# Opening of the attention stage: first block's normalisation shared between two engines, and the first QK projection's matmuls reordered

A Trainium2 kernel in raw Bass, reviewed for correctness before it was run.

## The reference

~~~python
import numpy as np
import jax
import jax.numpy as jnp
def _softmax(x, axis=-1):
    return jax.nn.softmax(x, axis=axis)
def _gelu(x):
    return jax.nn.gelu(x, approximate=True)
def _silu(x):
    return jax.nn.silu(x)
def _sigmoid(x):
    return jax.nn.sigmoid(x)
def _layernorm(x, axis=-1, eps=1e-05):
    m = jnp.mean(x, axis=axis, keepdims=True)
    v = jnp.var(x, axis=axis, keepdims=True)
    return (x - m) / jnp.sqrt(v + eps)
def _scatter_add(tgt, idx, src, axis=0):
    return tgt.at[idx].add(src)
def _segment_sum(src, seg, n):
    return jax.ops.segment_sum(src, seg, n)
kernel_name = 'mk_sandwich_d1_jaxref_r4_2019e7'
def setup_inputs(seed: int=0):
    np.random.seed(seed)
    _w = jnp.asarray
    def _L0_attn_setup():
        import math
        import jax, jax.numpy as jnp
        import numpy as np
        B, N, D_MODEL, H = (2, 1024, 512, 16)
        HEAD_DIM = D_MODEL // H
        CHUNK = 128
        def _slopes(n_heads):
            start = 2.0 ** (-2.0 ** (-(math.log2(n_heads) - 3)))
            return np.array([start ** (i + 1) for i in range(n_heads)], dtype=np.float32)
        def _lightning_attn(q, k, v):
            b, h, n, d = q.shape
            nc = n // CHUNK
            lam = jnp.exp(-jnp.asarray(_slopes(h)))
            pos = jnp.arange(CHUNK, dtype=jnp.float32)
            decay_q = lam[:, None] ** (pos + 1.0)
            decay_k = lam[:, None] ** (CHUNK - 1.0 - pos)
            diff = pos[:, None] - pos[None, :]
            causal = diff >= 0
            dmask = jnp.where(causal, lam[:, None, None] ** jnp.maximum(diff, 0.0), 0.0)
            lam_c = lam ** CHUNK
            def to_chunks(t):
                return t.reshape(b, h, nc, CHUNK, d).transpose(2, 0, 1, 3, 4)
            qc, kc, vc = (to_chunks(q), to_chunks(k), to_chunks(v))
            def step(S, inp):
                qb, kb, vb = inp
                inter = jnp.einsum('bhcd,bhde->bhce', qb * decay_q[None, :, :, None], S)
                scores = jnp.einsum('bhcd,bhed->bhce', qb, kb) * dmask[None]
                intra = jnp.einsum('bhce,bhed->bhcd', scores, vb)
                S_new = lam_c[None, :, None, None] * S + jnp.einsum('bhcd,bhce->bhde', kb * decay_k[None, :, :, None], vb)
                return (S_new, inter + intra)
            S0 = jnp.zeros((b, h, d, d), dtype=q.dtype)
            _, out = jax.lax.scan(step, S0, (qc, kc, vc))
            return out.transpose(1, 2, 0, 3, 4).reshape(b, h, n, d)
        key = jax.random.key(seed)
        kx, k1, k2, k3, k4 = jax.random.split(key, 5)
        scale = 1.0 / math.sqrt(D_MODEL)
        x = jax.random.normal(kx, (B, N, D_MODEL), dtype=jnp.float32)
        w_qkv = jax.random.normal(k1, (3 * D_MODEL, D_MODEL), dtype=jnp.float32) * scale
        b_qkv = jax.random.normal(k2, (3 * D_MODEL,), dtype=jnp.float32) * 0.01
        w_out = jax.random.normal(k3, (D_MODEL, D_MODEL), dtype=jnp.float32) * scale
        b_out = jax.random.normal(k4, (D_MODEL,), dtype=jnp.float32) * 0.01
        return {'x': x, 'w_qkv': w_qkv, 'b_qkv': b_qkv, 'w_out': w_out, 'b_out': b_out}
    _L0_attn_in = _L0_attn_setup()
    def _L0_ffn_setup():
        import jax, jax.numpy as jnp
        import numpy as np
        E = 8
        TOP_K = 2
        H = 512
        I_MOE = 352
        I_SH = 1408
        B, S = (2, 512)
        def _moe_forward(hidden_states, router_weight, gate_up_proj, down_proj, sh_gate_w, sh_up_w, sh_down_w, shared_gate_w):
            b, s, h = hidden_states.shape
            x = hidden_states.reshape(-1, h)
            shared = jnp.einsum('ti,hi->th', jax.nn.silu(x @ sh_gate_w.T) * (x @ sh_up_w.T), sh_down_w)
            logits = x @ router_weight.T
            probs = jax.nn.softmax(logits.astype(jnp.float32), axis=-1)
            top_v, top_i = jax.lax.top_k(probs, TOP_K)
            top_v = top_v / top_v.sum(axis=-1, keepdims=True)
            combine = (jax.nn.one_hot(top_i, E, dtype=top_v.dtype) * top_v[..., None]).sum(axis=1)
            out = jnp.zeros_like(x)
            for e in range(E):
                gu = x @ gate_up_proj[e].T
                gate, up = (gu[:, :I_MOE], gu[:, I_MOE:])
                cur = jax.nn.silu(gate) * up @ down_proj[e].T
                out = out + cur * combine[:, e:e + 1]
            out = out + jax.nn.sigmoid(x @ shared_gate_w.T) * shared
            return out.reshape(b, s, h)
        key = jax.random.key(seed)
        ks = jax.random.split(key, 8)
        scale = 0.02
        return {'hidden_states': jax.random.normal(ks[0], (B, S, H), dtype=jnp.float32), 'router_weight': jax.random.normal(ks[1], (E, H), dtype=jnp.float32) * scale, 'gate_up_proj': jax.random.normal(ks[2], (E, 2 * I_MOE, H), dtype=jnp.float32) * scale, 'down_proj': jax.random.normal(ks[3], (E, H, I_MOE), dtype=jnp.float32) * scale, 'sh_gate_w': jax.random.normal(ks[4], (I_SH, H), dtype=jnp.float32) * scale, 'sh_up_w': jax.random.normal(ks[5], (I_SH, H), dtype=jnp.float32) * scale, 'sh_down_w': jax.random.normal(ks[6], (H, I_SH), dtype=jnp.float32) * scale, 'shared_gate_w': jax.random.normal(ks[7], (1, H), dtype=jnp.float32) * scale}
    _L0_ffn_in = _L0_ffn_setup()
    _d = {'L0_attn_x': _L0_attn_in['x'], 'L0_attn_w_qkv': _L0_attn_in['w_qkv'], 'L0_attn_b_qkv': _L0_attn_in['b_qkv'], 'L0_attn_w_out': _L0_attn_in['w_out'], 'L0_attn_b_out': _L0_attn_in['b_out'], 'L0_ffn_router_weight': _L0_ffn_in['router_weight'], 'L0_ffn_gate_up_proj': _L0_ffn_in['gate_up_proj'], 'L0_ffn_down_proj': _L0_ffn_in['down_proj'], 'L0_ffn_sh_gate_w': _L0_ffn_in['sh_gate_w'], 'L0_ffn_sh_up_w': _L0_ffn_in['sh_up_w'], 'L0_ffn_sh_down_w': _L0_ffn_in['sh_down_w'], 'L0_ffn_shared_gate_w': _L0_ffn_in['shared_gate_w']}
    _x0 = _d['L0_attn_x']
    _d['L0_attn_x'] = jax.random.normal(jax.random.fold_in(jax.random.key(seed), 1), (4, 1024, 512), dtype=_x0.dtype)
    del _x0
    return _d
def reference(L0_attn_x, L0_attn_w_qkv, L0_attn_b_qkv, L0_attn_w_out, L0_attn_b_out, L0_ffn_router_weight, L0_ffn_gate_up_proj, L0_ffn_down_proj, L0_ffn_sh_gate_w, L0_ffn_sh_up_w, L0_ffn_sh_down_w, L0_ffn_shared_gate_w):
    def _L0_attn_ref(x, w_qkv, b_qkv, w_out, b_out):
        import math
        import jax, jax.numpy as jnp
        import numpy as np
        B, N, D_MODEL, H = (2, 1024, 512, 16)
        HEAD_DIM = D_MODEL // H
        CHUNK = 128
        def _slopes(n_heads):
            start = 2.0 ** (-2.0 ** (-(math.log2(n_heads) - 3)))
            return np.array([start ** (i + 1) for i in range(n_heads)], dtype=np.float32)
        def _lightning_attn(q, k, v):
            b, h, n, d = q.shape
            nc = n // CHUNK
            lam = jnp.exp(-jnp.asarray(_slopes(h)))
            pos = jnp.arange(CHUNK, dtype=jnp.float32)
            decay_q = lam[:, None] ** (pos + 1.0)
            decay_k = lam[:, None] ** (CHUNK - 1.0 - pos)
            diff = pos[:, None] - pos[None, :]
            causal = diff >= 0
            dmask = jnp.where(causal, lam[:, None, None] ** jnp.maximum(diff, 0.0), 0.0)
            lam_c = lam ** CHUNK
            def to_chunks(t):
                return t.reshape(b, h, nc, CHUNK, d).transpose(2, 0, 1, 3, 4)
            qc, kc, vc = (to_chunks(q), to_chunks(k), to_chunks(v))
            def step(S, inp):
                qb, kb, vb = inp
                inter = jnp.einsum('bhcd,bhde->bhce', qb * decay_q[None, :, :, None], S)
                scores = jnp.einsum('bhcd,bhed->bhce', qb, kb) * dmask[None]
                intra = jnp.einsum('bhce,bhed->bhcd', scores, vb)
                S_new = lam_c[None, :, None, None] * S + jnp.einsum('bhcd,bhce->bhde', kb * decay_k[None, :, :, None], vb)
                return (S_new, inter + intra)
            S0 = jnp.zeros((b, h, d, d), dtype=q.dtype)
            _, out = jax.lax.scan(step, S0, (qc, kc, vc))
            return out.transpose(1, 2, 0, 3, 4).reshape(b, h, n, d)
        b, n, dm = x.shape
        qkv = x @ w_qkv.T + b_qkv
        q, k, v = jnp.split(qkv, 3, axis=-1)
        def heads(t):
            return t.reshape(b, n, H, HEAD_DIM).transpose(0, 2, 1, 3)
        attn = _lightning_attn(heads(q), heads(k), heads(v))
        attn = attn.transpose(0, 2, 1, 3).reshape(b, n, dm)
        return attn @ w_out.T + b_out
    def _L0_ffn_ref(hidden_states, router_weight, gate_up_proj, down_proj, sh_gate_w, sh_up_w, sh_down_w, shared_gate_w):
        import jax, jax.numpy as jnp
        import numpy as np
        E = 8
        TOP_K = 2
        H = 512
        I_MOE = 352
        I_SH = 1408
        B, S = (2, 512)
        def _moe_forward(hidden_states, router_weight, gate_up_proj, down_proj, sh_gate_w, sh_up_w, sh_down_w, shared_gate_w):
            b, s, h = hidden_states.shape
            x = hidden_states.reshape(-1, h)
            shared = jnp.einsum('ti,hi->th', jax.nn.silu(x @ sh_gate_w.T) * (x @ sh_up_w.T), sh_down_w)
            logits = x @ router_weight.T
            probs = jax.nn.softmax(logits.astype(jnp.float32), axis=-1)
            top_v, top_i = jax.lax.top_k(probs, TOP_K)
            top_v = top_v / top_v.sum(axis=-1, keepdims=True)
            combine = (jax.nn.one_hot(top_i, E, dtype=top_v.dtype) * top_v[..., None]).sum(axis=1)
            out = jnp.zeros_like(x)
            for e in range(E):
                gu = x @ gate_up_proj[e].T
                gate, up = (gu[:, :I_MOE], gu[:, I_MOE:])
                cur = jax.nn.silu(gate) * up @ down_proj[e].T
                out = out + cur * combine[:, e:e + 1]
            out = out + jax.nn.sigmoid(x @ shared_gate_w.T) * shared
            return out.reshape(b, s, h)
        return _moe_forward(hidden_states, router_weight, gate_up_proj, down_proj, sh_gate_w, sh_up_w, sh_down_w, shared_gate_w)
    x = L0_attn_x
    x = x + _layernorm(_L0_attn_ref(_layernorm(x, axis=-1), L0_attn_w_qkv, L0_attn_b_qkv, L0_attn_w_out, L0_attn_b_out), axis=-1)
    x = x + _layernorm(_L0_ffn_ref(_layernorm(x, axis=-1), L0_ffn_router_weight, L0_ffn_gate_up_proj, L0_ffn_down_proj, L0_ffn_sh_gate_w, L0_ffn_sh_up_w, L0_ffn_sh_down_w, L0_ffn_shared_gate_w), axis=-1)
    return x
_drawn_inputs = setup_inputs
def setup_inputs(seed=0):
    import zlib
    import numpy as np
    out = dict(_drawn_inputs(seed))
    spreads = {}
    factors = {'L0_attn_b_out': 33.228}
    for name, (base, spread) in spreads.items():
        noise = np.random.default_rng([zlib.crc32(name.encode()), seed]).standard_normal(out[name].shape)
        drawn = base * np.exp(spread * noise) if base else spread * noise
        out[name] = jnp.asarray(drawn.astype(out[name].dtype))
    for name, factor in factors.items():
        out[name] = (out[name] * factor).astype(out[name].dtype)
    return out
~~~

## The kernel before

This version passed the check below.

Parts that the change does not touch are left out, as marked.

~~~python
import itertools
import math
from contextlib import ExitStack
import numpy as np
import concourse.bass as bass
from concourse import mybir
ALU = mybir.AluOpType
ACT = mybir.ActivationFunctionType
F32 = mybir.dt.float32
F32R = mybir.dt.float32r
I32 = mybir.dt.int32
AX = mybir.AxisListType
P = 128
D = 512
KT = D // P
HEADS, HD = 16, 32
GH = P // HD
G = HEADS // GH
TOK = 512
NC = TOK // P
NB = 8
SEQ = 1024
NCH = NB * NC
E, I_MOE, I_SH = 8, 352, 1408
NT = I_SH // P
NF = NB * NT
R = E + 1
EPS = 1e-5
RSQRT_GUESS = float(0x5F1FFFF9)
RSQRT_FIRST = (2.38924456, 0.703952253)
RSQRT_SCALE = (8 / 3 / RSQRT_FIRST[1]) ** 2
UNIT = 768
WGU, WDN = 2, 3
RAW = 3
NW = 16
WAS = 4
WAR = 2 * KT
RWW = KT * R
RWPAD = P - 2 * R
GT = 256
NG = (2 * NB * TOK + E * (GT - 1)) // GT
SUB = GT // P
SHORT = range(4, NG, 5)
FULL = NG - len(SHORT)
SUBS = [1 if g in SHORT else SUB for g in range(NG)]
GROUP = [g for g in range(NG) for s in range(SUBS[g])]
PART = [s for g in range(NG) for s in range(SUBS[g])]
FULLS = [sum(n == SUB for n in SUBS[:g]) for g in range(NG + 1)]
NJ = len(GROUP)
NZ = NG // 3
ZROWS = NG * GT // NZ
GU = 2 * I_MOE
DT = 3
DROWS = (P, P, I_MOE - 2 * P)
XG = 8
SPLITS_PER_STEP = 4
FW = 16
LEAD = 8
FINALS_FROM, FINALS_TO = 4, 4
LAST = (NB - 1) * NC
FINAL_GROUPS = [range(q, min(q + 2 * NC, LAST)) for q in range(0, LAST, 2 * NC)] + [range(LAST, NCH)]
FINAL_OF = {q: i for i, group in enumerate(FINAL_GROUPS) for q in group}
DX = D + 2
NY = 4
BEFORE = 7
INTERLEAVED = 62
BETWEEN_BLOCKS = 16
PERIOD, FILL_FROM = 44, 60
F_MOE = BEFORE * NT
PLACES = {
    "xin": (-31.52, -31.14, -18.03, -17.92,),
    "N1A": (-5.07,),
    "N1B": (-1.92,),
    "N1": (-1.67, 2.54, 2.87, 7.65,),
    "T1": (4.49, 5.52, 7.6, 8.12,),
    "wa": (3.51, 7.97, 8.26, 8.28, 8.94, 10.22, 10.68, 12.45, 13.8, 15.05, 16.73, 18.47, 23.22, 22.39, 22.92, 21.73,),
    "QK": (10.45, 10.56, 12.04, 13.66, 14.81, 14.95, 16.07, 16.43,),
    "xr": (27.13, 32.3, 42.61, 48.08,),
    "Z": (13.89, 15.32, 21.33, 22.5, 23.65, 23.78, 27.64, 27.9, 29.13, 29.3, 33.27, 35.14, 38.73, 42.29, 42.93, 45.06,),
    "QD": (21.59, 26.96, 34.86, 46,),
    "KT": (19.21, 29.28, 34.61, 46.53,),
    "S": (17.98, 20.2, 22.22, 22.51, 25.87, 26.54, 27.95, 29.25, 32.56, 33.09, 37.34, 37.62, 43.02, 43.07, 47.64, 47.81,),
    "V": (21.44, 22.15, 24.45, 25.52,),
    "IP": (24.98, 30.99, 40.28, 48.73,),
    "ST": (27.59, 31.41, 40.69, 50.1,),
    "OUT": (30.11, 35.5, 45.63, 50.81,),
    "LO": (36.01, 50.91,),
    "LN": (38.12, 53.23,),
    "L": (38.72, 53.49,),
    "LX": (40.86, 54.54,),
    "x1o": (42.87, 45.14, 55.25, 60.01,),
    "T2": (42.02, 45.02, 57.18, 57.65,),
    "xto": (59.66,),
    "R1": (58.72,),
    "R2": (59.18,),
    "SM1": (59.68,),
    "SM2": (59.95,),
# ... lines 98 to 106 left out
OPENING = {
    "xin": (0, 0, 0, 0,),
    "wa": (0.91, 5.64, 1.33, 2.02, 12.92, 5.69, 4.25, 0.87, 18.1, 18.24, 14.36, 14.78, 17.79, 17.58, 18.46, 27.17,),
    "W": (3.9, 4.16, 6.56, 7.48, 10.43, 10.13, 10.82, 11.73, 18.58, 15.76, 19.64, 18.78, 25.24, 22.84, 22.84, 25.06,),
    "ws": (16.22, 9.79, 17.24, 9.25, 19.16, 21.66, 28.21, 23.48, 32.67, 31.39, 31.98, 39.27, 40.36, 41.7, 40.49, 42.69,),
    "N1A": (1.77,),
    "N1B": (3,),
    "N1": (2.61, 3.16, 4.61, 5.61,),
    "T1": (4.47, 5.52, 6.47, 6.59,),
    "QK": (9.62, 10.15, 11.17, 11.76, 13.5, 13.85, 16.49, 17.47,),
    "Z": (14.25, 14.35, 21.42, 23.57, 25.91, 26.85, 27.4, 28.17, 33.5, 34.52, 36.12, 37.1, 38.82, 40.62, 42.64, 46.5,),
    "QD": (25.73, 32.4, 36.09, 45.43,),
    "KT": (19.8, 29.54, 35.59, 46.47,),
    "S": (20.27, 20.83, 24.93, 26.58, 27.18, 27.43, 28.76, 34.17, 36.17, 41.74, 41.74, 41.98, 43.66, 43.73, 45.6, 47.01,),
    "V": (20.83, 21.08, 21.93, 22.28,),
    "IP": (27.06, 34.62, 42.59, 48.34,),
    "ST": (27.81, 34.94, 43.77, 54.3,),
    "OUT": (32.69, 35.75, 45.82, 50.27,),
}
ARGS = {"Z": (NC, G), "S": (NC, G)}
def attention_offsets(a):
    s = []
    for kind, places in PLACES.items():
        if a == 0:
            places = OPENING.get(kind, places)
        if a == 0 and kind == "xto":
            continue
        shape = ARGS.get(kind, (len(places),) if len(places) > 1 else ())
        for args, at in zip(itertools.product(*(range(n) for n in shape)), places):
            s.append((at, (kind, a, *args)))
    if a == 0:
        for i in range(NZ):
            s.append((20 + 8 * (i // G) + i % G, ("zf", a, i)))
    return s
def split_here(n):
    return n < NT or F_MOE <= n < NF
def raw_turn(u):
    return u if u < 2 * NT else u - 2 * (F_MOE - NT)
def raw_unit(turn):
    return turn if turn < 2 * NT else turn + 2 * (F_MOE - NT)
def ffn_parts(n):
    first = [("GA", n)]
    second = [("UP", n), ("SI", n)]
    third = []
    f, t = divmod(n, NT)
    if n % F_MOE:
        first.insert(0, ("HH", n - 1))
        first.insert(1, ("HL", n - 1))
    for half, part in enumerate((first, second)):
        u = 2 * (n + 1) + half + RAW
        if u < 2 * NT or 2 * F_MOE <= u < 2 * NF:
            part.insert(0, ("raw", u))
        if split_here(n + 1):
            part.insert(0, ("SPL", n + 1, half))
    if n + 1 < NT:
        second.insert(1, ("wst", n + 1))
    if n % F_MOE:
        third += ffn_down(n - 1)
    if t == NT - 1 and n + 1 < F_MOE:
        second.append(("xti", f + 1))
    if NT <= n + WGU < F_MOE:
        second.append(("wl", n + WGU, 0))
    if NT <= n + WDN - 1 < F_MOE:
        third.append(("wl", n + WDN - 1, 1))
    return [first, second, third]
def ffn_last(n):
# ... lines 173 to 180 left out
def split_plan():
    queue = [(kind, g, n) for g in range(1, NG) for kind, count in (("WG", KT), ("WD", DT)) for n in range(count)]
    plan = []
    for j in range(NJ):
        step = []
        while queue:
            kind, g, n = queue[0]
            due = GROUP.index(g) - (kind == "WG") <= j
            if not due and (g > GROUP[j] + 1 or len(step) == SPLITS_PER_STEP):
                break
            step.append(queue.pop(0))
        plan.append(step)
    return plan
def moe_step(j):
# ... lines 195 to 197 left out
    def split():
        if splits:
            kind, g, n = splits.pop(0)
            out.append((kind, g, n))
            if kind == "WG" and n == KT - 1 and g + 2 < NG:
                out.append(("rgu", g + 2))
            if kind == "WD" and n == DT - 1 and g + 2 < NG:
                out.append(("rdn", g + 2))
    if live:
        out += [("GU", j, 0)]
    if j >= 2:
        out += [("MD", j - 2), ("yo", j - 2)]
        if j >= 4 and j - 4 + XG < NJ:
            out += [("xg", j - 4 + XG)]
    if j + 1 < NJ:
# ... lines 213 to 224 left out
SPLIT_PLAN = split_plan()
def final_chunk(q):
    return [("FX", q), ("fo", q)]
PASSES = {"T1": 2, "QK": 12, "V": 12, "KT": 2, "S": 4, "IP": 12, "ST": 4, "OUT": 12, "T2": 2, "R1": 12, "R2": 2, "RK": 1,
# ... lines 229 to 231 left out
def schedule():
# ... lines 233 to 237 left out
    given, filled, since = 0, 0, 0
    for at, piece in placed:
        if at >= FILL_FROM:
            if not given:
                seq += [("raw", u) for u in range(RAW)]
                for half in range(2):
                    seq += [("SPL", 0, half), ("raw", half + RAW)]
                seq += [("wst", 0)]
            aim = total * (at - FILL_FROM) / (placed[-1][0] - FILL_FROM)
            while filled < len(parts) and given + passes(parts[filled]) / 2 <= aim:
                if filled and filled % (3 * NT) == 0 and since < BETWEEN_BLOCKS:
                    break
                since = 0
# ... lines 251 to 258 left out
    for n in range(INTERLEAVED, F_MOE):
# ... lines 260 to 269 left out
        if k == 9:
            parts[2] += [("rdn", 2)]
        for i, p in enumerate(parts):
            seq += p
            stage = 3 * (n - INTERLEAVED) + i - 10
# ... lines 275 to 285 left out
    queue = []
    for i, group in enumerate(FINAL_GROUPS):
        if group[0] >= LAST:
            break
        for q in group:
            loads = [("fl", n) for n in range(LEAD + 1)] if q == 0 else [("fl", q + LEAD)] if q + LEAD < NCH else []
            queue += [loads + [("FA", q)]]
        queue += [[("FR", i)]] + [final_chunk(q) for q in group]
    queue[-1] += [("fx", c) for c in range(NC)]
    given = 0
    for i, part in enumerate(after):
        seq += [p for p in part if p[0] not in ("EV", "sho")]
        upto = max(0, (i - FINALS_FROM + 1) * len(queue) // (len(after) - FINALS_FROM - FINALS_TO))
        for p in queue[given:upto]:
            seq += p
        given = max(given, upto)
    for p in ffn_last(NF - 1):
        if p[0] not in ("EV", "sho"):
            seq += [p]
    for i, group in enumerate(FINAL_GROUPS):
        if group[0] >= LAST:
            seq += [("FA", q) for q in group] + [("FR", i)]
    for q in range(LAST, NCH):
        seq += [("FX", q), ("FY", q), ("fz", q)]
    return seq
PIECES = schedule()
PARTS = {"N1A": "V", "N1B": "V", "N1": "A", "W": "AV", "T1": "PAV", "QK": "PA", "V": "PV", "KT": "PV", "Z": "A", "QD": "V", "S": "PV",
         "IP": "PAV", "ST": "PV", "OUT": "PV", "LO": "V", "LN": "A", "L": "V", "LX": "A", "T2": "PAV", "R1": "PA", "R2": "PV",
         "SM1": "AV", "SM2": "V", "SM3": "V", "SM4": "V", "CM": "V", "RK": "PV", "PG": "V", "SP": "V",
         "SPL": "AV", "GA": "P", "UP": "P", "SI": "AV", "HH": "A", "HL": "V", "DN": "P", "EV": "A",
         "WG": "AV", "WD": "AV", "GU": "P", "HT": "PAV", "XT": "PAV", "MS": "AV", "MD": "PA",
         "FA": "V", "FR": "V", "FX": "A", "FY": "V",
         "zf": "G", "xin": "S", "xr": "S", "ws": "S", "x1o": "G", "xto": "G", "sc": "G", "sho": "G", "xg": "G", "rgu": "G", "rdn": "G",
         "wa": "S", "raw": "S", "wst": "S", "wl": "S", "xti": "S", "yo": "G", "fl": "S", "fx": "S", "fz": "S", "fo": "G"}
ORDER = {e: [p for p in PIECES if e in PARTS[p[0]]] for e in "PAVSG"}
PLACE = {e: {p: i + 1 for i, p in enumerate(ORDER[e])} for e in "PAV"}
BANKED = [p for p in ORDER["P"] if p[0] in
          ("T1", "QK", "V", "KT", "S", "IP", "ST", "OUT", "T2", "R1", "R2", "RK")]
ALONE = sum(p in BANKED for p in ORDER["P"][:ORDER["P"].index(("GA", 0))])
BANK = {p: i % 8 if i < ALONE else 6 + i % 2 for i, p in enumerate(BANKED)}
def bank_before(piece):
    i = BANKED.index(piece)
    return next((p for p in reversed(BANKED[:i]) if BANK[p] == BANK[piece]), None)
def last_alone(bank):
    return next(p for p in reversed(BANKED[:ALONE]) if BANK[p] == bank)
def done(engine, *piece):
    return PLACE[engine][piece]
R_THR = 0
R_LE = R_THR + 16
R_GIDX = R_LE + E * E
R_PCOL = R_GIDX + NG
R_CODE = R_PCOL + 1
R_TRI = R_CODE + NG
R_SUM = R_TRI + P
R_W = R_SUM + R
def build(nc, x, w_att, w_ffn, w_gu, w_dn, w_router, b_qk, b_v, b_out, t_mask, t_dq, t_dk, t_lam, t_blk, t_ident,
# ... lines 342 to 344 left out
    xt_d = nc.dram_tensor("xt_scratch", [NB, 2, P, KT * TOK], F32, kind="Internal").ap()
    acc_d = nc.dram_tensor("ffn_out", [NB * TOK + GT, D], F32, kind="Internal").ap()
    wfg_d = nc.dram_tensor("ffn_gate_up_split", [NT, P, 4 * D], F32, kind="Internal").ap()
    wfd_d = nc.dram_tensor("ffn_down_split", [NT, P, 2 * D], F32, kind="Internal").ap()
    ws_d = nc.dram_tensor("att_w_split", [NW, 2, P, D], F32, kind="Internal").ap()
    xs_d = nc.dram_tensor("x1_normed_by_expert", [NG * GT, DX], F32, kind="Internal").ap()
    wgu_d = w_gu.rearrange("e p n -> (e p) n")
    wdn_d = w_dn.rearrange("e p n -> (e p) n")
    with ExitStack() as ctx:
        def sb(name, shape, dt=F32, scope=ctx):
            return scope.enter_context(nc.sbuf_tensor(name, [P] + shape, dt))
        def sem(name):
            return ctx.enter_context(nc.semaphore(name))
# ... lines 358 to 477 left out
        ps = ctx.enter_context(nc.psum_tensor("banks", [P, 8, D], F32))
# ... lines 479 to 512 left out
        N_CONST, N_LATE = 3, 11
# ... lines 514 to 517 left out
        def pool_piece(pool, kind, *args):
# ... lines 519 to 534 left out
            elif kind == "xto":
                a, = args
                pool.wait_ge(v_piece, done("V", "T2", a, NC - 1))
                pool.dma_start(out=xt_d[a, 0], in_=xs_hi[:, :, :].rearrange("p k t -> p (k t)").bitcast(F32)).then_inc(xt_out, 16)
                pool.dma_start(out=xt_d[a, 1], in_=xs_lo[:, :, :].rearrange("p k t -> p (k t)").bitcast(F32)).then_inc(xt_out, 16)
# ... lines 540 to 615 left out
        def sp_piece(sp, kind, *args):
            if kind == "xin":
                a, c = args
                if a:
                    sp.wait_ge(p_piece, done("P", "T1", a - 1, c))
                sp.dma_start(out=xin[:, c, :], in_=x_d[a, c]).then_inc(x_in[c], 16)
            elif kind == "xr":
                a, c = args
                n = a * (NC // 2) + c // 2
                if n:
                    sp.wait_ge(x1_out[c % 2], 16 * n)
                    sp.wait_ge(a_piece, done("A", "LX", *divmod(n - 1, 2)))
                sp.dma_start(out=x1[:, c % 2, :], in_=x_d[a, c]).then_inc(xr_in[c % 2], 16)
            elif kind == "wa":
# ... lines 630 to 699 left out
            return 16 * (q // FW + 1)
        def three(pe, out_ap, l_hi, l_lo, r_hi, r_lo, start, stop):
            pe.matmul(out_ap, l_hi, r_hi, start=start, stop=False)
            pe.matmul(out_ap, l_hi, r_lo, start=False, stop=False)
            return pe.matmul(out_ap, l_lo, r_hi, start=False, stop=stop)
        def bank_of(piece):
            return ps[:, BANK[piece], :]
        def pe_evicted(pe, old):
            if "A" in PARTS[old[0]]:
                pe.wait_ge(a_piece, done("A", *old))
            if "V" in PARTS[old[0]]:
                pe.wait_ge(v_piece, done("V", *old))
        def pe_bank(pe, piece):
            old = bank_before(piece)
            if old:
                pe_evicted(pe, old)
            return bank_of(piece)
        def x1T(a):
            return (xs_hi, xs_lo) if a else (xt_hi, xt_lo)
        def pe_attention(pe, piece):
            kind, a, *args = piece
            b = pe_bank(pe, piece)
            if kind in ("T1", "T2"):
                c, = args
                pe.wait_ge(a_piece, done("A", "N1", a, c) if kind == "T1" else done("A", "LX", a, c // 2))
                normed = xn2[:, c, 0:D] if kind == "T2" else xin[:, c, :]
                for k in range(KT):
                    mm = pe.transpose(b[:, k * P:(k + 1) * P], normed[:, k * P:(k + 1) * P], ident[:, :])
            elif kind == "QK":
                m, = args
                if a:
                    pe.wait_ge(wa_in[m % WAS], w_landed(a, m))
                else:
                    pe.wait_ge(v_piece, done("V", "W", a, m))
                if m == 0:
                    pe.wait_ge(v_piece, done("V", "T1", a, NC - 1))
                for k in range(KT):
                    ks = slice(k * P, (k + 1) * P)
                    mm = three(pe, b, wa_hi[:, m % WAS, ks], wa_lo[:, m % WAS, ks], xa_hi[:, k, :], xa_lo[:, k, :],
                               k == 0, k == KT - 1)
            elif kind == "V":
                c, = args
                cs = slice(c * P, (c + 1) * P)
                if c == 0:
                    if a:
                        for k in range(KT):
                            pe.wait_ge(wa_in[k], w_landed(a, 8 + k))
                    else:
                        pe.wait_ge(v_piece, max(done("V", "W", a, 8 + k) for k in range(KT)))
                for k in range(KT):
                    mm = three(pe, b, xa_hi[:, k, cs], xa_lo[:, k, cs], wa_hi[:, k, :], wa_lo[:, k, :],
                               k == 0, k == KT - 1)
            elif kind == "KT":
                c, = args
                if c == 0:
                    pe.wait_ge(a_piece, done("A", "QK", a, 7))
                for g in range(G):
                    mm = pe.transpose(b[:, g * P:(g + 1) * P], kT[:, g, c * P:(c + 1) * P], ident[:, :])
            elif kind == "S":
                c, g = args
                pe.wait_ge(a_piece, done("A", "Z", a, c, g))
                if c == 0:
                    pe.wait_ge(a_piece, done("A", "QK", a, G + g))
                mm = pe.matmul(b, kT[:, g, c * P:(c + 1) * P], qz[:, g % 2].rearrange("p h t -> p (h t)"),
                               start=True, stop=True)
            elif kind == "IP":
                c, = args
                pe.wait_ge(v_piece, max(done("V", "S", a, c, G - 1), done("V", "V", a, c), done("V", "KT", a, c),
                                        done("V", "QD", a, c)))
                for g in range(G):
                    pe.matmul(b[:, g * P:(g + 1) * P], state[:, g, :], qT[:, g, c * P:(c + 1) * P], start=(g == 0), stop=False,
                              skip_group_check=True)
                for g in range(G):
                    cols = slice(g * P, (g + 1) * P)
                    for j in range(GH):
                        r = slice(j * HD, (j + 1) * HD)
                        mm = pe.matmul(b[r, cols], v[:, c, g * P + j * HD:g * P + (j + 1) * HD],
                                       probs[:, g, j, :], start=False, stop=(g == G - 1), skip_group_check=True)
            elif kind == "ST":
                c, = args
                for g in range(G):
                    gs = slice(g * P, (g + 1) * P)
                    mm = pe.matmul(b[:, gs], kd[:, gs], v[:, c, gs], start=True, stop=True)
            elif kind == "OUT":
                c, = args
                if c == 0:
# ... lines 786 to 788 left out
                    else:
                        pe.wait_ge(v_piece, max(done("V", "W", a, 12 + k) for k in range(KT)))
                pe.wait_ge(v_piece, done("V", "IP", a, c))
                for k in range(KT):
                    mm = three(pe, b, oT_hi[:, k, :], oT_lo[:, k, :], wa_hi[:, k, :], wa_lo[:, k, :],
                               k == 0, k == KT - 1)
            elif kind == "R1":
                pe.wait_ge(v_piece, done("V", "T2", a, NC - 1))
                for k in range(KT):
                    both = rw[:, k * 2 * R:k * 2 * R + P]
                    pe.matmul(b, both, x1T(a)[0][:, k, :], start=k == 0, stop=False)
                    mm = pe.matmul(b, both, x1T(a)[1][:, k, :], start=False, stop=k == KT - 1)
            elif kind == "R2":
                pe.wait_ge(a_piece, done("A", "R1", a))
                for c in range(NC):
                    mm = pe.matmul(b[:, c * R:(c + 1) * R], lgT[0:2 * R, c * P:(c + 1) * P],
                                   route[0:2 * R, R_SUM:R_SUM + R],
                                   start=True, stop=True)
            elif kind == "RK":
# ... lines 808 to 810 left out
                mm = pe.matmul(b[:, 0:NC * E], route[:, R_TRI:R_TRI + P], chosen[:, :, :].rearrange("p c e -> p (c e)"),
                               start=False, stop=True)
            mm.then_inc(p_piece, 1)
        def pe_ffn(pe, kind, n):
            f, t = divmod(n, NT)
            if kind in ("GA", "UP"):
# ... lines 817 to 831 left out
                for k in range(KT):
# ... lines 833 to 835 left out
                    elif kind == "GA" and t == 0 and k == 0:
                        pe.wait_ge(v_piece, done("V", "T2", 0, NC - 1))
                    mm = three(pe, dst, wgu_hi[:, n % WGU, ks], wgu_lo[:, n % WGU, ks],
                               xt_hi[:, k, :], xt_lo[:, k, :], k == 0, k == KT - 1)
                    if part and t == NT - 1 and k < KT - 1:
                        mm.then_inc(xt_used, 1)
            else:
                h_hi, h_lo = small(n)[2:]
# ... lines 844 to 848 left out
                for c in range(NC):
# ... lines 850 to 856 left out
                    if n == NF - 1 and c < NC - 1:
                        mm.then_inc(last_down, 1)
            mm.then_inc(p_piece, 1)
        def pe_moe(pe, kind, j, *args):
            g = GROUP[j]
# ... lines 862 to 892 left out
            elif kind == "MD":
# ... lines 894 to 899 left out
                for i, rows in enumerate(DROWS):
                    mm = three(pe, mout[j % 2], ht_hi[0:rows, i, :], ht_lo[0:rows, i, :], dn_hi[0:rows, g % 2, i, :],
                               dn_lo[0:rows, g % 2, i, :], i == 0, i == DT - 1)
            mm.then_inc(p_piece, 1)
        def chunked(b):
            return b.rearrange("p (k t) -> p k t", t=P)
        def act_attention(act, piece):
# ... lines 907 to 910 left out
            if kind in ("T1", "T2"):
                c, = args
                if a > (kind == "T2") and c == 0:
                    act.wait_ge(p_piece, done("P", *(("V", a - 1, NC - 1) if kind == "T1" else ("R1", a - 1))))
                    if kind == "T2":
                        act.wait_ge(xt_out, 32 * (a - 1))
                op = act.copy((xa_hi if kind == "T1" else x1T(a)[0])[:, :, c * P:(c + 1) * P], chunked(b))
            elif kind == "N1":
                c, = args
                act.wait_ge(v_piece, done("V", "N1B", a))
                op = act.activation(xin[:, c, :], xin[:, c, :], ACT.Identity, bias=nshift[:, c:c + 1],
                                    scale=nrstd[:, c:c + 1])
            elif kind == "LN":
                h, = args
                act.wait_ge(v_piece, done("V", "LO", a, h))
                for i in range(2):
                    op = act.activation(o[:, i, :], o[:, i, :], ACT.Identity, bias=oshift[:, i:i + 1],
# ... lines 928 to 946 left out
            elif kind == "QK":
                m, = args
                dst = qT if m < G else kT
                if a and m == 0:
                    act.wait_ge(p_piece, done("P", "IP", a - 1, NC - 1))
                op = act.activation(dst[:, m % G, :], b, ACT.Identity, bias=bqk[:, m:m + 1])
            elif kind == "Z":
                c, g = args
                if (c, g) == (0, 0):
                    act.wait_ge(a_piece, done("A", "QK", a, G - 1))
                if 4 * c + g >= 2:
                    act.wait_ge(p_piece, done("P", "S", a, *divmod(4 * c + g - 2, G)))
# ... lines 959 to 961 left out
            elif kind == "IP":
                c, = args
                if c or a:
                    act.wait_ge(p_piece, done("P", "OUT", *divmod(NC * a + c - 1, NC)))
                op = act.copy(oT_hi[:, :, :], chunked(b))
            elif kind == "R1":
# ... lines 968 to 1171 left out
                for i in range(SUB):
                    ve.tensor_scalar(xidx[:, :, i], at_page, pcol, float(i * P), ALU.add, ALU.add)
                ve.tensor_reduce(at_second[:, 0:ns].unsqueeze(2), second_picked, AX.X, ALU.add)
                chain(ve, ve.tensor_reduce(at_owner.unsqueeze(2), picked, AX.X, ALU.add))
                chain(ve, ve.tensor_tensor(at_shorts(at_owner), at_shorts(at_owner), at_second[:, 0:ns], ALU.add))
                op = ve.scalar_tensor_tensor(out=widx[:, :], in0=at_owner, scalar=float(P),
                                             in1=pcol.to_broadcast([P, NG]), op0=ALU.mult, op1=ALU.add)
            op.then_inc(v_piece, 1)
        def dve_attention(ve, piece):
            kind, a, *args = piece
            if "P" in PARTS[kind]:
                b = bank_of(piece)
                ve.wait_ge(p_piece, done("P", *piece))
            blk4 = slice(NC * a, NC * a + NC)
            if kind == "N1A":
                for c in range(NC):
                    ve.wait_ge(x_in[c], 16 * (a + 1))
                    op = ve.bn_stats(nst[:, c, :], xin[:, c, :])
            elif kind == "N1B":
                ve.wait_ge(v_piece, done("V", "N1A", a))
                for c in range(NC):
                    op = ve.bn_aggr(nmv[:, c, :], nst[:, c, :])
                chain(ve, op)
                if a:
                    ve.wait_ge(a_piece, done("A", "N1", a - 1, NC - 1))
                op = normalisers(ve, nmv, NC, nvs[:, :, :], nrstd[:, :], nrtmp[:, :], nshift[:, :])
            elif kind in ("T1", "T2"):
                c, = args
                cs = slice(c * P, (c + 1) * P)
                ve.wait_ge(a_piece, done("A", *piece))
                hi, lo = (xa_hi, xa_lo) if kind == "T1" else x1T(a)
                op = ve.tensor_tensor(lo[:, :, cs], chunked(b), hi[:, :, cs].bitcast(F32), ALU.subtract)
            elif kind == "W":
                u, = args
                ve.wait_ge(a_piece, done("A", *piece))
                op = ve.tensor_tensor(wa_lo[:, u % WAS, :], wa_raw(u), wa_hi[:, u % WAS, :].bitcast(F32),
                                      ALU.subtract)
            elif kind == "V":
                if a:
                    ve.wait_ge(p_piece, done("P", "ST", a - 1, args[0]))
                op = ve.tensor_tensor(v[:, args[0], :], b, bv[:, :], ALU.add)
            elif kind == "KT":
                c, = args
                if c == 0:
                    if a % (SEQ // TOK) == 0:
                        ve.memset(state[:, :, :], 0.0)
                op = ve.tensor_tensor(kd[:, :], b, dk[:, :], ALU.mult)
            elif kind == "QD":
                c, = args
                ve.wait_ge(a_piece, done("A", "Z", a, c, G - 1))
                op = ve.tensor_tensor(qT[:, :, c * P:(c + 1) * P], qT[:, :, c * P:(c + 1) * P], dq[:, :, :], ALU.mult)
            elif kind == "S":
                c, g = args
                op = ve.tensor_tensor(probs[:, g, :, :], chunked(b), mask[:, GH * g:GH * (g + 1), :], ALU.mult)
            elif kind == "IP":
                ve.wait_ge(a_piece, done("A", *piece))
                op = ve.tensor_tensor(oT_lo[:, :, :], chunked(b), oT_hi[:, :, :].bitcast(F32), ALU.subtract)
            elif kind == "ST":
                chain(ve, ve.tensor_tensor(state_new[:, :, :], chunked(b),
                                           blk[:, :].unsqueeze(1).to_broadcast([P, G, P]), ALU.mult))
                for g in range(G):
                    op = ve.scalar_tensor_tensor(out=state[:, g, :], in0=state[:, g, :], scalar=lam[:, g:g + 1],
                                                 in1=state_new[:, g, :], op0=ALU.mult, op1=ALU.add)
            elif kind == "OUT":
                op = ve.tensor_tensor(o[:, args[0] % 2, :], b, bo[:, :], ALU.add)
            elif kind == "LO":
                h, = args
                ve.wait_ge(v_piece, done("V", "OUT", a, 2 * h + 1))
                pair_stats(ve, o)
                op = normalisers(ve, pmv, 2, pvs[:, :, :], orstd[:, :], prtmp[:, :], oshift[:, :])
            elif kind == "L":
                h, = args
                n = 2 * a + h
                ve.wait_ge(a_piece, done("A", "LN", a, h))
                for i in range(2):
                    ve.wait_ge(xr_in[i], 16 * (n + 1))
# ... lines 1248 to 1250 left out
                if n:
                    ve.wait_ge(a_piece, done("A", "LX", *divmod(n - 1, 2)))
                op = normalisers(ve, pmv, 2, pvs[:, :, :], lrstd[:, :], prtmp[:, :], lshift[:, :])
            elif kind == "R2":
                op = ve.tensor_copy(lg[:, :, :], b[:, 0:NC * R].rearrange("p (c r) -> p c r", r=R))
            elif kind == "SM1":
                ve.wait_ge(v_piece, done("V", "R2", a))
                l8 = lg[:, :, 0:E]
                chain(ve, ve.tensor_reduce(sm["max"][:, :, :], l8, AX.X, ALU.max))
# ... lines 1260 to 1385 left out
                    c = i - LAST
                    if c < NC - 1:
                        ve.wait_ge(last_down, c + 1)
                    else:
                        ve.wait_ge(p_piece, done("P", "DN", NF - 1))
                    chain(ve, ve.scalar_tensor_tensor(out=fsh[:, i, :], in0=acc[:, c, :], scalar=sig[:, i:i + 1],
                                                      in1=fsh[:, i, :], op0=ALU.mult, op1=ALU.add))
                op = ve.bn_stats(fst[:, i, :], fsh[:, i, :])
            elif kind == "FR":
                group = FINAL_GROUPS[i]
                own = slice(group[0], group[-1] + 1)
                ve.wait_ge(v_piece, done("V", "FA", group[-1]))
                for q in group:
                    op = ve.bn_aggr(fmv[:, q, :], fst[:, q, :])
                chain(ve, op)
                rsqrt(ve, fmv[:, own, 1], len(group), fvs[:, :, own], frstd[:, own], frtmp[:, own])
                op = ve.scalar_tensor_tensor(out=fshift[:, own], in0=fmv[:, own, 0], scalar=-1.0, in1=frstd[:, own],
                                             op0=ALU.mult, op1=ALU.mult)
            elif kind == "FY":
                ve.wait_ge(a_piece, done("A", "FX", i))
                ve.wait_ge(fx1_in[i - LAST], 16)
                op = ve.tensor_tensor(fsh[:, i, :], fsh[:, i, :], fx1[:, i - LAST, :], ALU.add)
            op.then_inc(v_piece, 1)
        block = ctx.enter_context(nc.Block())
        ATT = ("N1A", "N1B", "N1", "W", "T1", "QK", "V", "KT", "Z", "QD", "S", "IP", "ST", "OUT", "LO", "LN", "L", "LX", "T2", "R1", "R2",
               "SM1", "SM2", "SM3", "SM4", "CM", "RK", "PG")
        FFN = ("SPL", "GA", "UP", "SI", "HH", "HL", "DN")
        MOE = ("WG", "WD", "GU", "HT", "XT", "MS", "MD")
        @block.sync
        def _(sp):
            for p in ORDER["S"]:
                sp_piece(sp, *p)
            for i in range(FW):
                sp.wait_ge(out_stored[i], 16 * len(range(i, LAST, FW)))
            sp.wait_ge(last_stored, 16 * NC)
        @block.gpsimd
        def _(pool):
            for i in range(SUB):
                pool.memset(unused_row[i], 0.0).then_inc(const_p, 1)
            pool.wait_ge(wr_in[WAR - 1], 16)
            pool.dma_start(out=xn2[:, 1, 0:RWW + RWPAD], in_=w_router).then_inc(late_in, 16)
            pool.dma_start(out=bv[:, :], in_=b_v.partition_broadcast(P)).then_inc(late_in, 16)
            pool.dma_start(out=bo[:, :], in_=b_out.partition_broadcast(P)).then_inc(late_in, 16)
            for dst, src in ((mask, t_mask), (dq, t_dq), (dk, t_dk), (lam, t_lam), (blk, t_blk), (rank, t_rank),
                             (route, t_route), (ids, t_ids)):
                pool.dma_start(out=dst[tuple([slice(None)] * len(dst.shape))], in_=src).then_inc(late_in, 16)
            for p in ORDER["G"]:
                pool_piece(pool, *p)
        @block.tensor
        def _(pe):
            pe.wait_ge(const_in, 16 * N_CONST)
            for p in ORDER["P"]:
                if p == ("R1", 0):
                    pe.wait_ge(const_v, 8)
                    pe.wait_ge(const_a, 1)
                if p[0] in ATT:
                    pe_attention(pe, p)
                elif p[0] in FFN:
# ... lines 1444 to 1447 left out
        def _(act):
# ... lines 1449 to 1452 left out
            for p in ORDER["A"]:
                if p == ("QK", 0, 0):
                    act.wait_ge(const_in, 16 * N_CONST)
                elif p == ("LN", 0, 0):
                    act.wait_ge(late_in, 16 * N_LATE)
                    act.copy(rw[:, KT * 2 * R:], xn2[:, 1, RWW:RWW + RWPAD])
                    act.copy(rw_halves[:, :, 0, :], rw_raw).then_inc(const_a, 1)
                if p[0] in ATT:
                    act_attention(act, p)
                elif p[0] in FFN:
# ... lines 1463 to 1470 left out
        def _(ve):
# ... lines 1472 to 1477 left out
            for p in ORDER["V"]:
                if p == ("N1B", 0):
                    ve.wait_ge(const_in, 16 * N_CONST)
                elif p == late:
# ... lines 1482 to 1498 left out
def decay_tables():
# ... lines 1500 to 1510 left out
    return {
# ... lines 1512 to 1517 left out
        "rank": np.tile(np.arange(E, 0, -1, dtype=f), (P, 1)),
        "newton": np.tile(np.array([RSQRT_SCALE, -RSQRT_SCALE, 64 / 9], f), (P, 1)),
# ... lines 1520 to 1534 left out
def kernel(L0_attn_x, L0_attn_w_qkv, L0_attn_b_qkv, L0_attn_w_out, L0_attn_b_out, L0_ffn_router_weight,
# ... lines 1536 to 1539 left out
    A = np.asarray
# ... lines 1541 to 1567 left out
    args = {n: nc.dram_tensor(n, list(a.shape), mybir.dt.from_np(a.dtype), kind="ExternalInput").ap()
            for n, a in arrays.items()}
    out = nc.dram_tensor("out", [NB * TOK, D], F32, kind="ExternalOutput").ap()
# ... lines 1571 to 1574 left out
~~~

## The change

The change shortens the start of the kernel, where the first token block has no other work to hide behind. For block 0, the odd chunks of the input normalisation move from the Scalar engine to the Vector engine as a new piece `N1V`, so two engines normalise the four chunks in parallel. The first QK tile now runs its eight matmuls against `xa_hi` once the Scalar engine's rounded halves are ready. It waits for the Vector engine's residuals `xa_lo` only before its last four matmuls.

~~~diff
--- before.py
+++ after.py
@@ -132,9 +132,12 @@
         if a == 0 and kind == "xto":
             continue
         shape = ARGS.get(kind, (len(places),) if len(places) > 1 else ())
         for args, at in zip(itertools.product(*(range(n) for n in shape)), places):
-            s.append((at, (kind, a, *args)))
+            if (a, kind) == (0, "N1") and args[0] % 2:
+                s.append((at, ("N1V", a, *args)))
+            else:
+                s.append((at, (kind, a, *args)))
     if a == 0:
         for i in range(NZ):
             s.append((20 + 8 * (i // G) + i % G, ("zf", a, i)))
     return s
@@ -308,9 +311,9 @@
     for q in range(LAST, NCH):
         seq += [("FX", q), ("FY", q), ("fz", q)]
     return seq
 PIECES = schedule()
-PARTS = {"N1A": "V", "N1B": "V", "N1": "A", "W": "AV", "T1": "PAV", "QK": "PA", "V": "PV", "KT": "PV", "Z": "A", "QD": "V", "S": "PV",
+PARTS = {"N1A": "V", "N1B": "V", "N1": "A", "N1V": "V", "W": "AV", "T1": "PAV", "QK": "PA", "V": "PV", "KT": "PV", "Z": "A", "QD": "V", "S": "PV",
          "IP": "PAV", "ST": "PV", "OUT": "PV", "LO": "V", "LN": "A", "L": "V", "LX": "A", "T2": "PAV", "R1": "PA", "R2": "PV",
          "SM1": "AV", "SM2": "V", "SM3": "V", "SM4": "V", "CM": "V", "RK": "PV", "PG": "V", "SP": "V",
          "SPL": "AV", "GA": "P", "UP": "P", "SI": "AV", "HH": "A", "HL": "V", "DN": "P", "EV": "A",
          "WG": "AV", "WD": "AV", "GU": "P", "HT": "PAV", "XT": "PAV", "MS": "AV", "MD": "PA",
@@ -720,9 +723,14 @@
             kind, a, *args = piece
             b = pe_bank(pe, piece)
             if kind in ("T1", "T2"):
                 c, = args
-                pe.wait_ge(a_piece, done("A", "N1", a, c) if kind == "T1" else done("A", "LX", a, c // 2))
+                if kind == "T2":
+                    pe.wait_ge(a_piece, done("A", "LX", a, c // 2))
+                elif a or c % 2 == 0:
+                    pe.wait_ge(a_piece, done("A", "N1", a, c))
+                else:
+                    pe.wait_ge(v_piece, done("V", "N1V", a, c))
                 normed = xn2[:, c, 0:D] if kind == "T2" else xin[:, c, :]
                 for k in range(KT):
                     mm = pe.transpose(b[:, k * P:(k + 1) * P], normed[:, k * P:(k + 1) * P], ident[:, :])
             elif kind == "QK":
@@ -730,8 +738,18 @@
                 if a:
                     pe.wait_ge(wa_in[m % WAS], w_landed(a, m))
                 else:
                     pe.wait_ge(v_piece, done("V", "W", a, m))
+                if (a, m) == (0, 0):
+                    pe.wait_ge(a_piece, done("A", "T1", a, NC - 1))
+                    for i, w in enumerate((wa_hi, wa_lo)):
+                        for k in range(KT):
+                            pe.matmul(b, w[:, 0, k * P:(k + 1) * P], xa_hi[:, k, :], start=(i == 0 and k == 0), stop=False)
+                    pe.wait_ge(v_piece, done("V", "T1", a, NC - 1))
+                    for k in range(KT):
+                        mm = pe.matmul(b, wa_hi[:, 0, k * P:(k + 1) * P], xa_lo[:, k, :], start=False, stop=(k == KT - 1))
+                    mm.then_inc(p_piece, 1)
+                    return
                 if m == 0:
                     pe.wait_ge(v_piece, done("V", "T1", a, NC - 1))
                 for k in range(KT):
                     ks = slice(k * P, (k + 1) * P)
@@ -1192,10 +1210,14 @@
                 for c in range(NC):
                     op = ve.bn_aggr(nmv[:, c, :], nst[:, c, :])
                 chain(ve, op)
                 if a:
-                    ve.wait_ge(a_piece, done("A", "N1", a - 1, NC - 1))
+                    ve.wait_ge(a_piece, done("A", "N1", a - 1, NC - 1 if a > 1 else NC - 2))
                 op = normalisers(ve, nmv, NC, nvs[:, :, :], nrstd[:, :], nrtmp[:, :], nshift[:, :])
+            elif kind == "N1V":
+                c, = args
+                ve.wait_ge(v_piece, done("V", "N1B", a))
+                op = ve.tensor_scalar(xin[:, c, :], xin[:, c, :], nrstd[:, c:c + 1], nshift[:, c:c + 1], ALU.mult, ALU.add)
             elif kind in ("T1", "T2"):
                 c, = args
                 cs = slice(c * P, (c + 1) * P)
                 ve.wait_ge(a_piece, done("A", *piece))
@@ -1406,9 +1428,9 @@
                 ve.wait_ge(fx1_in[i - LAST], 16)
                 op = ve.tensor_tensor(fsh[:, i, :], fsh[:, i, :], fx1[:, i - LAST, :], ALU.add)
             op.then_inc(v_piece, 1)
         block = ctx.enter_context(nc.Block())
-        ATT = ("N1A", "N1B", "N1", "W", "T1", "QK", "V", "KT", "Z", "QD", "S", "IP", "ST", "OUT", "LO", "LN", "L", "LX", "T2", "R1", "R2",
+        ATT = ("N1A", "N1B", "N1", "N1V", "W", "T1", "QK", "V", "KT", "Z", "QD", "S", "IP", "ST", "OUT", "LO", "LN", "L", "LX", "T2", "R1", "R2",
                "SM1", "SM2", "SM3", "SM4", "CM", "RK", "PG")
         FFN = ("SPL", "GA", "UP", "SI", "HH", "HL", "DN")
         MOE = ("WG", "WD", "GU", "HT", "XT", "MS", "MD")
         @block.sync
~~~

## The check

The check is the build for the chip, then a run in the instruction-level simulator with its race detector on. The run must end, and the outputs must be finite and agree with the reference within bounds. The ways it can end:

A. it passes
B. a data race: two accesses to the same memory (SBUF, PSUM or DRAM) that nothing orders, a PSUM bank conflict among them
C. a semaphore race: a wait that different increments can meet, or an increment or clear that is not ordered with a wait and can change what the wait sees
D. deadlock or hang: instructions wait on each other for ever, whether the build finds the cycle, the simulator stops, or the run times out
E. NaN or inf turns up in an output or on the way
F. wrong values: finite, but they differ from the reference by more than the check allows
G. a read of memory that was never written or still holds another tile's data, or an access out of bounds
H. the build refuses the kernel: no space, an operand or instruction that the hardware rules do not allow, or a check of the builder such as low-precision accumulation
I. the chip stops the program with an error

## The review, before the run

**Order on the Vector queue (highest risk).** `N1V` waits on its own engine's counter: `ve.wait_ge(v_piece, done("V", "N1B", a))`. If the piece were placed before `N1B`, Vector would stop for ever.
- In `OPENING`, `N1B` is at 3 and `N1` at (2.61, 3.16, 4.61, 5.61). Only 2.61 precedes `N1B`, and that is chunk 0, which stays on Scalar.
- The moved chunks sit at 3.16 and 5.61, both after `N1B`.
- Vector's order is N1A, N1B, N1V 1, W 0, W 1, T1 0, T1 1, N1V 3, T1 2, W 2, T1 3.
- T1 1 needs only N1V 1, which is earlier. N1V 3 needs nothing later than `N1B`. There is no cycle through PE or Scalar.

**`xin`.**
- `N1V` overwrites a chunk in place. The earlier reader is `bn_stats` in `N1A`; the `N1B` count covers it, and `N1A` had already waited on `x_in[c]`.
- PE reads odd chunks only after `pe.wait_ge(v_piece, done("V", "N1V", a, c))`. Even chunks and later blocks keep the `a_piece` wait.
- The next block's load waits on PE's `T1`, so it follows the Vector write transitively.

**`nrstd` and `nshift`.**
- They are read after `N1B`'s last operation has incremented `v_piece`.
- For block 1 they are rewritten after `NC - 1 if a > 1 else NC - 2`, which is `N1(0, 2)`, the last Scalar reader. `N1(0, 3)` no longer exists there, so the old lookup would have failed.
- The Vector readers are covered as well. `N1B(1)` waits for `N1A(1)` at 44 − 5.07 = 38.93, which counts past N1V 3 at 5.61.

**QK(0,0).**
- `wa_hi` and `wa_lo` slot 0 are covered by the `W` wait on Vector, which itself waited on Scalar.
- All four chunks of `xa_hi` are covered by `done("A", "T1", a, NC - 1)`, since Scalar's pieces count in order.
- `xa_lo` is covered by the later `v_piece` wait, before any matmul reads it.
- The products are hi·hi, lo·hi and hi·lo over four k slices, so 12 matmuls, the same set as `three`.
- There is one `start` on the first matmul and one `stop` on the last. Waits inside the group leave the accumulation intact.

**Counts.** The branch does `mm.then_inc(p_piece, 1)` and then `return`, so the common increment is not reached a second time. `PLACE` is rebuilt from `ORDER`, so Scalar's two fewer pieces and Vector's two extra ones shift every later threshold consistently.

**PSUM.** The first four banked pieces are the T1s in banks 0 to 3, and QK(0,0) takes bank 4 with no predecessor. Starting QK while Vector still reads T1 3 in bank 3 gives no bank conflict. `W(0, 4)` may reuse slot 0 only after the piece's final matmul, by which time the `wa_lo` reads are done.

**Operands and dispatch.** The `tensor_scalar` argument order matches the existing `xidx` call. The scalars are two [P, 1] columns already used as Scalar's bias and scale. By the VectorE scalar-operands section of the Trainium skill they need one common dtype, and no visible line suggests they differ. Input and output coincide exactly, so a two-port mode would not corrupt them. `N1V` is in `PARTS` and `ATT`, and being `"V"` only it takes no bank.

**Numerics.** The affine is the same, with possibly different last-bit rounding on two chunks. The first QK tile only changes its summation order. A near tie in the router's top two could in principle flip, but the chance is very small.

**Least trust.** The least certain place is an unseen line that still names `("N1", 0, 1)` or `("N1", 0, 3)`, or that indexes `PASSES` without a default. Both visible users of `done("A", "N1", …)` were updated. `PASSES` appears to hold PE work, and Scalar-only `N1` was handled before.

Chances: A 93%, B 2%, C 0.5%, D 1.5%, E 0.3%, F 1%, G 0.4%, H 1.2%, I 0.1%.

Forecast: A

## The result

The version passed the check. It also gave the right result on a Trainium2 chip.

## Which parts matter

Each of these was run through the same check:

- the change without its part at lines 734 to 734 (from `if m == 0:`) of the kernel before: passed the check

## Why

**Vector waiting on its own counter.** `N1V` opens with `ve.wait_ge(v_piece, done("V", "N1B", a))`, so it must stand after `N1B` in Vector's code order. In `OPENING`, `N1A` is at 1.77 and `N1B` at 3, and the moved chunks 1 and 3 are at 3.16 and 5.61. By the printed places Vector's order is N1A, N1B, N1V 1, W 0, W 1, T1 0, T1 1, N1V 3, T1 2, W 2, T1 3, so `N1B` is place 2 and the wait can be met.

Taking the even chunks instead would have put chunk 0 at 2.61, ahead of `N1B`. `N1B` would then be place 3, and Vector would wait for 3 while only `N1A` had counted, and stop there for ever (not run).

**Fresh statistics as scalar operands.** N1V 1 directly follows the piece that writes `nrstd` and `nshift`. The VectorE page of the Trainium skill reports that a [P, 1] statistic used by the very next Vector operation is read stale without a semaphore. The same `wait_ge` is that semaphore, so it is needed even on one engine. Leaving it out was not run.

**PE through T1.** PE T1 1 waits for N1V 1. The Scalar and Vector halves of T1 1 follow PE, and N1V 3 comes after them on Vector. PE T1 3 then waits for N1V 3. Every holder stands earlier in its engine's order than the pieces that depend on it, so no cycle closes. Keeping the old Scalar lookup for odd chunks would fail, because `PLACE["A"]` has no `("N1", 0, 1)`.

**`xin` and the statistics in block 1.**
- `xin` is reloaded after `sp.wait_ge(p_piece, done("P", "T1", a - 1, c))`, and PE had already waited for the Vector write.
- `nrstd` and `nshift` are rewritten after `NC - 1 if a > 1 else NC - 2`, which selects `N1(0, 2)`, Scalar's last reader in block 0.
- The Vector readers are covered because `N1B` of block 1 waits for `N1A` of block 1, at 44 − 5.07 = 38.93.

**First QK tile.** Eight matmuls read `xa_hi` after the wait for `done("A", "T1", a, NC - 1)`. The last four read `xa_lo` after `pe.wait_ge(v_piece, done("V", "T1", a, NC - 1))`. There is one start, one stop and 12 products, the same set as `three`. The pause is harmless because nothing else writes bank 4 meanwhile; the four T1 pieces hold banks 0 to 3.

`mm.then_inc(p_piece, 1)` followed by `return` gives one increment. Without the `return`, the ordinary loop would recompute the tile and the common increment would count a second time. Every later `p_piece` threshold would then be met one piece early (not run).

**What the runs decide.** With the new QK branch left out, the kernel also passed. The branch is therefore not needed for correctness, and the normalisation split stands without it. The branch without the split was not run, nor was any of the slips above. No times are shown, so a gain in speed is not established.

## On a chip

The version also gave the right result on a Trainium2 chip, so the stale-read hazard that the VectorE page describes did not appear in that result. One right result does not cover other timings; for those the argument rests on the waits in the code. The cost of the two engines' shares on the chip is not shown.

## The review in hindsight

The forecast was right. The deciding step was to lay the `OPENING` places out as Vector's real queue, noting that "Only 2.61 precedes `N1B`, and that is chunk 0, which stays on Scalar." That closed the self-wait, and the block 1 lookup and the single `p_piece` increment were then checked too.

One statement is firmer than the printed code allows: "`W(0, 4)` may reuse slot 0 only after the piece's final matmul". Scalar's wait for that reuse is in lines left out. What can be seen is that the QK piece still counts once, on its last matmul, so any such wait keeps its meaning. The review also did not say that N1V 1, as the next Vector piece after `N1B`, is the same-engine stale-scalar case, although it did find the ordering that covers it.

## What to carry to other kernels

When a piece moves from one engine to another, list the new engine's queue in order and check that every wait on that engine's own counter names an earlier piece. Then find every lookup of the old engine's piece, including those in the next trip that protect shared scalars. Keep a semaphore between a Vector operation that writes a [P, 1] statistic and the next one that reads it as a scalar, since the VectorE page reports stale reads there. When a branch ends a piece early, count its increments: exactly one, on the last instruction.
